# A change to a kernel

A Trainium2 kernel in Tile. Each change is traced through the code before it is run; then its result is given, and at the end why.

## The inputs

From the reference program:

~~~python
kernel_name = 'mk_seq_preln_d1_jaxref_r4_bfeaa9'
_drawn_inputs = setup_inputs
def setup_inputs(seed: int=0):
    np.random.seed(seed)
    _w = jnp.asarray
    def _L0_attn_setup():
        import jax, jax.numpy as jnp
        import numpy as np
        from jax import lax
        DIM = 256
        B, N = (4, 1024)
        def _rmsnorm(x, gamma):
            scale = jnp.asarray(x.shape[-1], x.dtype) ** 0.5
            norm = jnp.sqrt(jnp.sum(x * x, axis=-1, keepdims=True))
            return x / jnp.maximum(norm, 1e-12) * scale * gamma
        key = jax.random.key(seed)
        k1, k2 = jax.random.split(key)
        x = jax.random.normal(k1, (B, N, DIM), dtype=jnp.float32)
        w_qkva = jax.random.normal(k2, (3 * DIM, DIM), dtype=jnp.float32) * DIM ** (-0.5)
        gamma = jnp.ones((DIM,), dtype=jnp.float32)
        return {'x': x, 'w_qkva': w_qkva, 'gamma': gamma}
    _L0_attn_in = _L0_attn_setup()
    def _L0_ffn_setup():
        import jax, jax.numpy as jnp
        import numpy as np
        D_MODEL = 256
        HIDDEN = 1024
        NUM_ROUTED = 7
        TOP_K = 2
        def _swiglu(x_flat, wg, wu, wd):
            g = jnp.einsum('nd,edh->enh', x_flat, wg)
            u = jnp.einsum('nd,edh->enh', x_flat, wu)
            h = jax.nn.silu(g) * u
            return jnp.einsum('enh,ehd->end', h, wd)
        key = jax.random.key(seed)
        ks = jax.random.split(key, 8)
        s = 0.02
        return {'x': jax.random.normal(ks[0], (4, 512, D_MODEL), jnp.float32), 'router_w': jax.random.normal(ks[1], (NUM_ROUTED, D_MODEL), jnp.float32) * s, 'w_gate': jax.random.normal(ks[2], (NUM_ROUTED, D_MODEL, HIDDEN), jnp.float32) * s, 'w_up': jax.random.normal(ks[3], (NUM_ROUTED, D_MODEL, HIDDEN), jnp.float32) * s, 'w_down': jax.random.normal(ks[4], (NUM_ROUTED, HIDDEN, D_MODEL), jnp.float32) * s, 'sw_gate': jax.random.normal(ks[5], (1, D_MODEL, HIDDEN), jnp.float32) * s, 'sw_up': jax.random.normal(ks[6], (1, D_MODEL, HIDDEN), jnp.float32) * s, 'sw_down': jax.random.normal(ks[7], (1, HIDDEN, D_MODEL), jnp.float32) * s}
    _L0_ffn_in = _L0_ffn_setup()
    _d = {'L0_attn_x': _L0_attn_in['x'], 'L0_attn_w_qkva': _L0_attn_in['w_qkva'], 'L0_attn_gamma': _L0_attn_in['gamma'], 'L0_ffn_router_w': _L0_ffn_in['router_w'], 'L0_ffn_w_gate': _L0_ffn_in['w_gate'], 'L0_ffn_w_up': _L0_ffn_in['w_up'], 'L0_ffn_w_down': _L0_ffn_in['w_down'], 'L0_ffn_sw_gate': _L0_ffn_in['sw_gate'], 'L0_ffn_sw_up': _L0_ffn_in['sw_up'], 'L0_ffn_sw_down': _L0_ffn_in['sw_down']}
    _x0 = _d['L0_attn_x']
    _d['L0_attn_x'] = jax.random.normal(jax.random.fold_in(jax.random.key(seed), 1), (4, 1024, 256), dtype=_x0.dtype)
    del _x0
    return _d
def setup_inputs(seed=0):
    import zlib
    import numpy as np
    out = dict(_drawn_inputs(seed))
    spreads = {'L0_attn_gamma': (1.0, 0.2)}
    factors = {'L0_ffn_router_w': 4.691,
     'L0_ffn_w_gate': 3.991,
     'L0_ffn_w_up': 3.944,
     'L0_ffn_w_down': 3.948,
     'L0_ffn_sw_gate': 2.85,
     'L0_ffn_sw_up': 2.817,
     'L0_ffn_sw_down': 2.818}
    for name, (base, spread) in spreads.items():
        noise = np.random.default_rng([zlib.crc32(name.encode()), seed]).standard_normal(out[name].shape)
        drawn = base * np.exp(spread * noise) if base else spread * noise
        out[name] = jnp.asarray(drawn.astype(out[name].dtype))
    for name, factor in factors.items():
        out[name] = (out[name] * factor).astype(out[name].dtype)
    return out
~~~

## The kernel

This version passes the check below.

~~~python
from collections import deque
from contextlib import ExitStack
import concourse.bass as bass
import concourse.tile as tile
from concourse import mybir
from concourse.bass import ts
from concourse.masks import make_identity, make_upper_triangular
from concourse._compat import with_exitstack
FP = mybir.dt.float32
AF = mybir.ActivationFunctionType
ALU = mybir.AluOpType
AX = mybir.AxisListType
P = 128
LN_EPS = 1e-5
NORM2_MIN = 1e-24
@with_exitstack
def kernel_body(
    ctx: ExitStack,
    tc: tile.TileContext,
    x: bass.AP,
    w_qkva: bass.AP,
    gamma: bass.AP,
    router_w: bass.AP,
    w_gate: bass.AP,
    w_up: bass.AP,
    w_down: bass.AP,
    sw_gate: bass.AP,
    sw_up: bass.AP,
    sw_down: bass.AP,
    out: bass.AP,
):
    nc = tc.nc
    B, S, D = x.shape
    E, _, F = w_gate.shape
    ND = D // P
    NF = F // P
    NO = w_qkva.shape[0] // P
    TB = 512
    NT = TB // P
    BPB = S // TB
    NBLK = B * BPB
    NTILE = NBLK * NT
    EARLY = 5
    LAG = 4
    LA, NA = 512, 14
    LB, NB = 256, 5
    LC, NC = 128, 6
    NS = 1
    SLOTS = NA * LA + NB * LB + NC * LC
    NU = 2 * B * S // LC // 2
    places = [(b, j) for j in range(BPB) for b in range(B)]
    x_t = x.rearrange("b (j t p) d -> b j p t d", p=P, t=NT)
    out_t = out.rearrange("b (j t p) d -> b j p t d", p=P, t=NT)
    const = ctx.enter_context(tc.tile_pool(name="const", bufs=1))
    res = ctx.enter_context(tc.tile_pool(name="res", bufs=1))
    work = ctx.enter_context(tc.tile_pool(name="work", bufs=2))
    small = ctx.enter_context(tc.tile_pool(name="small", bufs=2))
    hp = ctx.enter_context(tc.tile_pool(name="hp", bufs=16))
    blk = ctx.enter_context(tc.tile_pool(name="blk", bufs=12))
    wp = ctx.enter_context(tc.tile_pool(name="wp", bufs=2))
    sp = ctx.enter_context(tc.tile_pool(name="sp", bufs=NF // 2))
    ps_mm = ctx.enter_context(tc.tile_pool(name="ps_mm", bufs=6, space=bass.MemoryType.PSUM))
    ps_o = ctx.enter_context(tc.tile_pool(name="ps_o", bufs=2, space=bass.MemoryType.PSUM))
    ordered = {mybir.EngineType.PE, mybir.EngineType.DVE, mybir.EngineType.Activation, mybir.EngineType.SP}
    ctx.enter_context(tc.manual_schedule(engines=ordered))
    xs = tc.dram_tile([SLOTS, D], FP, name="xs")
    ys = tc.dram_tile([SLOTS, D], FP, name="ys")
    FH = F // 2
    NP = NF // 2
    sums_of = tc.dram_tile([(E + 1) * NP, P, 4 * 2 * P], FP, name="sums_of")
    acc = [res.tile([P, NT, D], FP, tag=f"acc{s}", name=f"acc{s}") for s in range(NBLK)]
    xnT = [None] * NBLK
    full = [P, NTILE, E]
    oh = [res.tile(full, FP, tag=f"oh{k}", name=f"oh{k}") for k in range(2)]
    wt = [res.tile([P, NTILE], FP, tag=f"wt{k}", name=f"wt{k}") for k in range(2)]
    lg = res.tile(full, FP, tag="lg", name="lg")
    pre = res.tile(full, FP, tag="pre", name="pre")
    tot = res.tile([P, E, NTILE], FP, tag="tot", name="tot")
    mv2 = res.tile([P, NTILE, 2], FP, tag="mv2", name="mv2")
    roots = res.tile([P, NBLK + 2, 2 * NT], FP, tag="roots", name="roots")
    rstd = {}
    def load_x(s):
        b, j = places[s]
        nc.sync.dma_start(out=acc[s], in_=x_t[b, j])
    for t in range(NT):
        queue = nc.sync if t % 2 == 0 else nc.scalar
        queue.dma_start(out=acc[0][:, t, :], in_=x_t[0, 0][:, t, :])
    gam = const.tile([ND, P], FP, tag="gam", name="gam")
    nc.scalar.dma_start(out=gam, in_=gamma.rearrange("(c p) -> c p", p=P))
    wq = [blk.tile([P, NO // 2, D], FP, tag="blk", name=f"wq{k}") for k in range(2)]
    for k in range(2):
        nc.sync.dma_start(
            out=wq[k], in_=w_qkva.rearrange("(k o p) d -> k p o d", k=2, p=P)[k]
        )
    rw = work.tile([E, D], FP, tag="row", name="rw", bufs=8)
    nc.scalar.dma_start(out=rw, in_=router_w)
    for s in range(1, 4):
        load_x(s)
    def two_matrices(name, gate, up):
        t = wp.tile([P, 2, ND, F], FP, tag="wgu", name=f"wgu{name}")
        for k, w in enumerate((gate, up)):
            nc.sync.dma_start(out=t[:, k], in_=w.rearrange("(c p) f -> p c f", p=P))
        return t
    def third_matrix(name, down):
        t = wp.tile([P, NF, D], FP, tag="wd", name=f"wd{name}")
        nc.sync.dma_start(out=t, in_=down.rearrange("(c p) f -> p c f", p=P))
        return t
    shared = [two_matrices("_s", sw_gate[0], sw_up[0]), third_matrix("_s", sw_down[0])]
    for s in range(4, NBLK):
        load_x(s)
    ident = const.tile([P, P], FP, tag="ident", name="ident")
    make_identity(nc, ident)
    zero = const.tile([P, 1, D], FP, tag="zero", name="zero")
    nc.gpsimd.memset(zero, 0.0)
    zeros = nc.sync.dma_start(
        out=xs.rearrange("(p r) d -> p r d", p=P), in_=zero.to_broadcast([P, SLOTS // P, D])
    )
    nc.sync.dma_start(
        out=ys[SLOTS - (NC - NS) * LC :, :].rearrange("(p r) d -> p r d", p=P),
        in_=zero.to_broadcast([P, NC - NS, D]),
    )
    below = const.tile([P, P], FP, tag="below", name="below")
    make_upper_triangular(nc, below, val=1.0, diag=False)
    ones = const.tile([P, P], FP, tag="ones", name="ones")
    nc.gpsimd.memset(ones, 1.0)
    prio = const.tile([P, E], FP, tag="prio", name="prio")
    for e in range(E):
        nc.gpsimd.memset(prio[:, e : e + 1], float(E - e))
    step_i = const.tile([P, NU], mybir.dt.int32, tag="step_i", name="step_i")
    nc.gpsimd.iota(step_i, pattern=[[1, NU]], base=0, channel_multiplier=0)
    step = const.tile([P, NU], FP, tag="step", name="step")
    nc.gpsimd.tensor_copy(step, step_i)
    going = const.tile([P, E, NTILE], FP, tag="going", name="going")
    nc.gpsimd.memset(going, 1.0)
    nc.gpsimd.memset(going[:, :, 0:1], 0.0)
    def stats(s, mv, which):
        for t in range(NT):
            st = small.tile([P, 6], FP, tag="st", name=f"st{which}_{s}_{t}", bufs=4)
            nc.vector.bn_stats(st, acc[s][:, t, :])
            nc.vector.bn_aggr(mv[:, t, :], st)
    def normalized(s, t, mv, scale, which):
        xn = work.tile([P, D], FP, tag="row", name=f"xn{which}_{s}_{t}", bufs=8)
        nc.vector.tensor_scalar(
            xn, acc[s][:, t, :], mv[:, t, 0:1], scale[:, t : t + 1], ALU.subtract, ALU.mult
        )
        return xn
    def transposed(xn, s, which):
        dst = blk.tile([P, ND, TB], FP, tag="blk", name=f"T{which}_{s}")
        pts = [ps_mm.tile([P, TB], FP, tag="mm", name=f"pt{which}_{s}_{c}") for c in range(ND)]
        for t in range(NT):
            for c in range(ND):
                nc.tensor.transpose(pts[c][:, ts(t, P)], xn[t][:, ts(c, P)], ident)
        for c in range(ND):
            nc.scalar.copy(dst[:, c, :], pts[c])
        return dst
    xn1, hT, xn2, made, last = {}, {}, {}, {}, {}
    mv1 = {}
    def stats1(s):
        mv1[s] = small.tile([P, NT, 2], FP, tag="mv1", name=f"mv1_{s}", bufs=3)
        stats(s, mv1[s], 1)
    def norm(two, one):
        n = max(one - 2, 0) if one is not None else two
        root = roots[:, n if two is not None else NBLK + one]
        if two is not None:
            nc.vector.tensor_scalar_add(root[:, :NT], mv2[:, ts(two, NT), 1], LN_EPS)
        if one is not None:
            v = mv1[one][:, :, 1]
            nc.vector.tensor_scalar(root[:, NT:], v, LN_EPS, NORM2_MIN / D, ALU.add, ALU.mult)
            nc.vector.tensor_tensor(root[:, NT:], root[:, NT:], v, ALU.max)
        at = slice(0 if two is not None else NT, 2 * NT if one is not None else NT)
        nc.vector.reciprocal(root[:, at], root[:, at])
        nc.scalar.activation(root[:, at], root[:, at], AF.Sqrt)
        if two is not None:
            rstd[two] = root[:, :NT]
            mv = mv2[:, ts(two, NT), :]
            xn2[two] = [normalized(two, t, mv, rstd[two], 2) for t in range(NT)]
        if one is not None:
            xn1[one] = [normalized(one, t, mv1[one], root[:, NT:], 1) for t in range(NT)]
    def turn1(s):
        hT[s] = transposed(xn1.pop(s), s, 1)
    def qkva(s, c):
        b, j = places[s]
        ps = {}
        for k, part in ((2, "a"), (1, "kv"), (0, "q")):
            ps[part] = ps_mm.tile([P, TB], FP, tag="mm", name=f"{part}_{s}_{c}")
            for kc in range(ND):
                nc.tensor.matmul(
                    ps[part],
                    lhsT=wqT[:, kc, ts(k * ND + c, P)],
                    rhs=hT[s][:, kc, :],
                    start=(kc == 0),
                    stop=(kc == ND - 1),
                )
        a = hp.tile([P, TB], FP, tag="h", name=f"a_{s}_{c}")
        nc.scalar.activation(a, ps["a"], AF.Sigmoid)
        y = hp.tile([P, TB], FP, tag="h", name=f"y_{s}_{c}")
        nc.vector.tensor_tensor_scan(
            y, a, ps["kv"], 0.0 if j == 0 else last[b, c], ALU.mult, ALU.add
        )
        qy = hp.tile([P, TB], FP, tag="h", name=f"qy_{s}_{c}")
        nc.vector.tensor_mul(qy, ps["q"], y)
        if j + 1 < BPB:
            last[b, c] = const.tile([P, 1], FP, tag=f"last{b}_{c}", name=f"last{b}_{c}")
            nc.vector.tensor_copy(last[b, c], y[:, TB - 1 : TB])
        made[s, c] = qy
    def residual(s, c):
        qy = made.pop((s, c))
        pt = ps_o.tile([P, NT, P], FP, tag="o", name=f"pt_y{s}_{c}")
        for t in range(NT):
            nc.tensor.transpose(pt[:, t, :], qy[:, ts(t, P)], ident)
        nc.vector.tensor_add(acc[s][:, :, ts(c, P)], pt, acc[s][:, :, ts(c, P)])
    def stats2(s):
        stats(s, mv2[:, ts(s, NT), :], 2)
    def turn2(s):
        xnT[s] = transposed(xn2.pop(s), s, 2)
    def logits(s):
        pl = ps_o.tile([P, NT, E], FP, tag="o", name=f"pl_{s}")
        for t in range(NT):
            for c in range(ND):
                nc.tensor.matmul(
                    pl[:, t, :],
                    lhsT=xnT[s][:, c, ts(t, P)],
                    rhs=rwT[:, c, :],
                    start=(c == 0),
                    stop=(c == ND - 1),
                )
        nc.vector.tensor_copy(lg[:, ts(s, NT), :], pl)
    def weight_sums(e):
        w = shared[0] if e == E else two_matrices(f"_sum{e}", w_gate[e], w_up[e])
        kept = []
        for p in range(NP):
            t = sp.tile([P, 4, 2, P], FP, tag="s", name=f"s_sum{e}_{p}")
            lo, hi = ts(p, P), slice(FH + p * P, FH + (p + 1) * P)
            a11, a12 = w[:, :, 0, lo], w[:, :, 1, lo]
            a21, a22 = w[:, :, 0, hi], w[:, :, 1, hi]
            s1, s2, s3, s4 = (t[:, k] for k in range(4))
            nc.gpsimd.tensor_tensor(s1, a21, a22, ALU.add)
            nc.gpsimd.tensor_tensor(s3, a11, a21, ALU.subtract)
            nc.gpsimd.tensor_tensor(s2, s1, a11, ALU.subtract)
            nc.gpsimd.tensor_tensor(s4, a12, s2, ALU.subtract)
            nc.sync.dma_start(
                out=sums_of[e * NP + p], in_=t.rearrange("p k m f -> p (k m f)")
            )
            kept.append(t)
        return kept
    def route(g, first, n):
        at = slice(first, first + n)
        part = [P, n, E]
        prio_b = prio.unsqueeze(1).broadcast_to(part)
        def largest(logits, k):
            m = small.tile([P, n], FP, tag=f"m{k}", name=f"m{k}_{g}")
            nc.vector.tensor_reduce(m, logits, AX.X, ALU.max)
            hot = oh[k][:, at, :]
            nc.vector.tensor_tensor(hot, logits, m.unsqueeze(2).broadcast_to(part), ALU.is_equal)
            nc.vector.tensor_mul(hot, hot, prio_b)
            mp = small.tile([P, n], FP, tag=f"mp{k}", name=f"mp{k}_{g}")
            nc.vector.tensor_reduce(mp, hot, AX.X, ALU.max)
            nc.vector.tensor_tensor(hot, hot, mp.unsqueeze(2).broadcast_to(part), ALU.is_equal)
            return m, hot
        m1, oh1 = largest(lg[:, at, :], 0)
        rest = small.tile(part, FP, tag="rest", name=f"rest_{g}")
        nc.vector.scalar_tensor_tensor(rest, oh1, -3.0e38, lg[:, at, :], ALU.mult, ALU.add)
        yield
        m2, oh2 = largest(rest, 1)
        dm = small.tile([P, n], FP, tag="dm", name=f"dm_{g}")
        nc.vector.tensor_sub(dm, m1, m2)
        nc.scalar.activation(wt[0][:, at], dm, AF.Sigmoid)
        nc.scalar.activation(wt[1][:, at], dm, AF.Sigmoid, scale=-1.0)
        both = small.tile(part, FP, tag="both", name=f"both_{g}")
        nc.vector.tensor_add(both, oh1, oh2)
        yield
        yield
        for what, lhsT in (("pre", below), ("tot", ones)):
            ps = ps_o.tile(part, FP, tag="o", name=f"p{what}_{g}")
            nc.tensor.matmul(ps, lhsT=lhsT, rhs=both, start=True, stop=True)
            if what == "pre":
                nc.vector.tensor_copy(pre[:, at, :], ps)
            else:
                nc.vector.tensor_copy(tot[:, :, at].rearrange("p e t -> p t e"), ps)
    def row(name, shape=None):
        shape = shape or [P, E]
        if shape[0] == P and len(shape) == 3 and shape[1] * shape[2] > D // 4:
            return work.tile(shape, FP, tag="row", name=name, bufs=8)
        return small.tile(shape, FP, tag=name, name=name, bufs=1)
    def scan(name, src, keep, shape):
        flat = (lambda v: v.rearrange("p a b -> p (a b)")) if len(shape) == 3 else (lambda v: v)
        t = row(name, shape)
        nc.vector.tensor_tensor_scan(flat(t), flat(keep), flat(src), 0.0, ALU.mult, ALU.add)
        return t
    def over(name, n, size, first, k):
        bounds = row(f"{name}_b", [P, k])
        nc.vector.tensor_scalar(bounds, step[:, :k], float(size), float(first), ALU.mult, ALU.add)
        cmp = row(f"{name}_c", [P, E, k])
        nc.vector.tensor_tensor(
            cmp,
            n.unsqueeze(2).broadcast_to([P, E, k]),
            bounds.unsqueeze(1).broadcast_to([P, E, k]),
            ALU.is_gt,
        )
        r = row(name)
        nc.vector.tensor_reduce(r, cmp, AX.X, ALU.add)
        return r
    def owner(name, ends, k):
        cmp = row(f"{name}_c", [P, k, E])
        nc.vector.tensor_tensor(
            cmp,
            ends.unsqueeze(1).broadcast_to([P, k, E]),
            step[:, :k].unsqueeze(2).broadcast_to([P, k, E]),
            ALU.is_le,
        )
        r = row(name, [P, k])
        nc.vector.tensor_reduce(r, cmp, AX.X, ALU.add)
        nc.vector.tensor_scalar_min(r, r, float(E - 1))
        whole = small.tile([P, k], mybir.dt.int32, tag=f"{name}_i", name=f"{name}_i", bufs=1)
        nc.vector.tensor_copy(whole, r)
        return whole
    to, own = [], {}
    def places_of_tokens():
        upto = scan("upto", tot, going, [P, E, NTILE])
        count = row("count")
        nc.vector.tensor_copy(count, upto[:, :, NTILE - 1])
        c = over("c", count, LC, 0, NU)
        yield
        half_c = over("half_c", c, 2, 1, NU // 2)
        odd = row("odd")
        nc.vector.scalar_tensor_tensor(odd, half_c, -2.0, c, ALU.mult, ALU.add)
        nodd = row("nodd", [P, 1])
        nc.vector.tensor_reduce(nodd, odd, AX.X, ALU.add)
        nc.vector.tensor_scalar(nodd, nodd, E - 0.5, None, ALU.is_gt)
        nc.vector.tensor_add(c[:, E - 1 : E], c[:, E - 1 : E], nodd)
        yield
        def ends(name, v):
            e = scan(f"{name}_end", v, ones[:, :E], [P, E])
            s = row(f"{name}_start")
            nc.vector.tensor_sub(s, e, v)
            return s, e
        def granted(name, v, n, over=None):
            s, e = ends(f"{name}_want", v)
            if over is not None:
                nc.vector.tensor_scalar(s, s, over, None, ALU.add)
            g = row(name)
            nc.vector.tensor_scalar(g, s, -1.0, float(n), ALU.mult, ALU.add)
            nc.vector.tensor_scalar_max(g, g, 0.0)
            nc.vector.tensor_tensor(g, g, v, ALU.min)
            return g, e[:, E - 1 : E]
        fa = over("fa", c, 4, 3, NU // 4)
        three = row("three")
        nc.vector.scalar_tensor_tensor(three, fa, -4.0, c, ALU.mult, ALU.add)
        nc.vector.tensor_scalar(three, three, 2.5, None, ALU.is_gt)
        na, all_ = granted("na", fa, NA)
        more_, _ = granted("na3", three, NA, all_)
        nc.vector.tensor_add(na, na, more_)
        sa, ea = ends("na", na)
        left = row("left")
        nc.vector.scalar_tensor_tensor(left, na, -4.0, c, ALU.mult, ALU.add)
        nc.vector.tensor_scalar_max(left, left, 0.0)
        nb, _ = granted("nb", over("fb", left, 2, 1, NU // 2), NB)
        sb, eb = ends("nb", nb)
        yield
        last_ = row("last")
        nc.vector.scalar_tensor_tensor(last_, nb, -2.0, left, ALU.mult, ALU.add)
        sc, ec = ends("nc", last_)
        base = row("base")
        nc.vector.tensor_scalar_mul(base, sa, float(LA))
        bound = [row("bound0"), row("bound1")]
        nc.vector.tensor_scalar_mul(bound[0], na, float(LA))
        nc.vector.scalar_tensor_tensor(bound[1], nb, float(LB), bound[0], ALU.mult, ALU.add)
        shift = [row("shift0"), row("shift1")]
        at_b = row("at_b")
        nc.vector.tensor_scalar(at_b, sb, float(LB), float(NA * LA), ALU.mult, ALU.add)
        nc.vector.tensor_sub(at_b, at_b, bound[0])
        nc.vector.tensor_sub(shift[0], at_b, base)
        at_c = row("at_c")
        nc.vector.tensor_scalar(
            at_c, sc, float(LC), float(NA * LA + NB * LB), ALU.mult, ALU.add
        )
        nc.vector.tensor_sub(at_c, at_c, bound[1])
        nc.vector.tensor_sub(shift[1], at_c, at_b)
        yield
        def wide(v):
            return v.unsqueeze(1).broadcast_to(full)
        nc.vector.tensor_sub(upto, upto, tot)
        rank = row("rank", full)
        nc.vector.tensor_add(rank, pre, upto.rearrange("p e t -> p t e"))
        slot = row("slot", full)
        nc.vector.tensor_add(slot, rank, wide(base))
        for k in range(2):
            more = row("more", full)
            nc.vector.tensor_tensor(more, rank, wide(bound[k]), ALU.is_ge)
            nc.vector.tensor_mul(more, more, wide(shift[k]))
            nc.vector.tensor_add(slot, slot, more)
            if k == 0:
                yield
        for k in range(2):
            nc.vector.tensor_mul(oh[k], oh[k], slot)
            r = row(f"slot{k}", [P, NTILE])
            nc.vector.tensor_reduce(r, oh[k], AX.X, ALU.add)
            whole = res.tile([P, NTILE], mybir.dt.int32, tag=f"to{k}", name=f"to{k}")
            nc.vector.tensor_copy(whole, r)
            to.append(whole)
        yield
        own["a"] = owner("own_a", ea, NA)
        own["b"] = owner("own_b", eb, NB)
        own["c"] = owner("own_c", ec, NC)
        taken = small.tile([P, 1], mybir.dt.int32, tag="taken", name="taken", bufs=1)
        nc.vector.tensor_copy(taken, ec[:, E - 1 : E])
        own["taken"] = taken
    sent = []
    def behind(later, earlier):
        wait = mybir.DependencyInfo(mybir.DependencyClass.Sync, mybir.DependencyReason.DATA)
        tc.add_manual_dep(later.ins, earlier.ins.name, wait)
    def scatter(q):
        s, t = divmod(q, NT)
        xn = work.tile([P, D], FP, tag="row", name=f"xo_{q}", bufs=8)
        nc.vector.tensor_scalar(
            xn, acc[s][:, t, :], mv2[:, q, 0:1], rstd[s][:, t : t + 1], ALU.subtract, ALU.mult
        )
        for k in range(2):
            ins = nc.gpsimd.indirect_dma_start(
                out=xs,
                out_offset=bass.IndirectOffsetOnAxis(ap=to[k][:, q : q + 1], axis=0),
                in_=xn,
                in_offset=None,
            )
            tc.declare_no_dep(ins.ins, group="slots", reason="rows of different slots")
            tc.add_to_no_dep_group("slots", ins.ins)
            behind(ins, zeros)
            sent.append(ins)
        if t == NT - 1:
            scattered.add(s)
            sums_back(s)
    scattered, sums = set(), {}
    def sums_back(s):
        if s in scattered and s in sums:
            nc.vector.tensor_copy(acc[s], sums.pop(s))
    class Job:
        n = TB
        n_hidden, n_output = NF, NT
        turn_at = NF - 2
        out_after = range(NF)
        common = None
        def load_weights(self):
            pass
        def load_rows(self):
            pass
        def load_sums(self, p):
            pass
        def load_last(self):
            pass
        def turn(self):
            pass
        def end(self):
            pass
        def tile(self, pool, shape, tag, what):
            if self.common is None:
                return pool.tile(shape, FP, tag=tag, name=f"{what}{self.name}")
            if what not in self.common:
                self.common[what] = pool.tile(shape, FP, tag=tag, name=f"{what}_spare")
            return self.common[what]
        def hidden(self, f):
            n = self.n
            if f == 0:
                self.h = []
            ps = []
            for m, what in enumerate("gu"):
                ps.append(ps_mm.tile([P, TB], FP, tag="mm", name=f"{what}_{self.name}_{f}"))
                for c in range(ND):
                    nc.tensor.matmul(
                        ps[-1][:, :n],
                        lhsT=self.w[0][:, m, c, ts(f, P)],
                        rhs=self.x[:, c, :n],
                        start=(c == 0),
                        stop=(c == ND - 1),
                    )
            self.swiglu(*ps, f, n)
        def swiglu(self, pg, pu, f, n):
            sg = self.tile(hp, [P, TB], "h", f"sg{f}")
            nc.scalar.activation(sg[:, :n], pg[:, :n], AF.Silu)
            h = self.tile(hp, [P, TB], "h", f"h{f}")
            nc.vector.tensor_mul(h[:, :n], pu[:, :n], sg[:, :n])
            self.h.append(h)
        def output(self, t):
            po = ps_o.tile([P, D], FP, tag="o", name=f"o_{self.name}_{t}")
            for f in range(NF):
                nc.tensor.matmul(
                    po,
                    lhsT=self.h[f][:, ts(t, P)],
                    rhs=self.w[1][:, f, :],
                    start=(f == 0),
                    stop=(f == NF - 1),
                )
            self.take(po, t)
    class Shared(Job):
        def __init__(self, s):
            self.s, self.name, self.w = s, f"s{s}", shared
            if s == EARLY - 1:
                self.turn_at = self.n_hidden - 1
        x = property(lambda self: xnT[self.s])
        def swiglu(self, pg, pu, f, n):
            sg = hp.tile([P, TB], FP, tag="h", name=f"sg_{self.name}_{f}")
            nc.scalar.activation(sg, pg, AF.Sigmoid)
            nc.vector.tensor_mul(sg, pg, sg)
            h = hp.tile([P, TB], FP, tag="h", name=f"h_{self.name}_{f}")
            nc.vector.tensor_mul(h, pu, sg)
            self.h.append(h)
        def take(self, po, t):
            s = self.s
            if t == 0:
                self.sum = acc[s] if s in scattered else None
                if self.sum is None:
                    self.sum = blk.tile([P, NT, D], FP, tag="blk", name=f"sum{s}")
            nc.vector.tensor_add(self.sum[:, t, :], po, acc[s][:, t, :])
            if self.sum is not acc[s] and t == NT - 1:
                sums[s] = self.sum
                sums_back(s)
    class Big(Job):
        n_hidden, turn_at, out_after = 2 * NP, NP + 1, range(0, 2 * NP, 2)
        def token_sums(self):
            half = self.n // 2
            t = blk.tile([P, 4, TB // 2], FP, tag="blk", name=f"t_{self.name}")[:, :, :half]
            b11, b12 = self.x[:, 0, :half], self.x[:, 0, half : self.n]
            b21, b22 = self.x[:, 1, :half], self.x[:, 1, half : self.n]
            nc.vector.tensor_sub(t[:, 0], b12, b11)
            nc.vector.tensor_sub(t[:, 1], b22, t[:, 0])
            nc.vector.tensor_sub(t[:, 2], b22, b12)
            nc.vector.tensor_sub(t[:, 3], b21, t[:, 1])
            self.b = {"11": b11, "21": b21, "22": b22}
            self.b.update((f"t{k + 1}", t[:, k]) for k in range(4))
        def product(self, to, p, a, b, more=False):
            lo, hi = ts(p, P), slice(FH + p * P, FH + (p + 1) * P)
            for m in range(2):
                w = self.w[0][:, m]
                if a[0] == "s":
                    lhsT = self.sums_[p][:, int(a[1]) - 1, m]
                else:
                    lhsT = {"11": w[:, 0, lo], "12": w[:, 1, lo], "22": w[:, 1, hi]}[a]
                nc.tensor.matmul(
                    to[:, m, :],
                    lhsT=lhsT,
                    rhs=self.b[b],
                    start=not more and m == 0,
                    stop=True,
                    skip_group_check=True,
                )
        def bank(self, what, p):
            t = ps_mm.tile([P, 2, TB // 2], FP, tag="mm", name=f"{what}_{self.name}_{p}")
            return t[:, :, : self.n // 2]
        def row(self, what, p):
            t = hp.tile([P, 2, TB // 2], FP, tag="h", name=f"{what}_{self.name}_{p}")
            return t[:, :, : self.n // 2]
        def first(self, p):
            c11, s2t2 = self.bank("c11", p), self.bank("st", p)
            self.product(c11, p, "11", "11")
            self.product(s2t2, p, "s2", "t2")
            v = self.row("v", p)
            nc.scalar.copy(v, s2t2)
            nc.vector.tensor_add(v, c11, v)
            self.c11[p], self.v[p] = c11, v
        def hidden(self, k):
            p, second = divmod(k, 2)
            half, n = self.n // 2, self.n
            if k == 0:
                self.h, self.c11, self.v, self.part = [None] * NF, {}, {}, {}
                self.first(0)
            if not second:
                c12, c21 = self.bank("c12", p), self.bank("c21", p)
                self.product(c12, p, "s1", "t1")
                self.product(c21, p, "s3", "t3")
                lo, hi = (
                    blk.tile([P, 2, TB], FP, tag="blk", name=f"gu{r}_{self.name}_{p}")
                    for r in range(2)
                )
                w = self.row("w", p)
                nc.vector.tensor_add(w, c12, self.v[p])
                nc.vector.tensor_add(hi[:, :, half:n], c21, w)
                self.part[p] = c12, c21, lo, hi
                if p + 1 < NP:
                    self.first(p + 1)
                if p:
                    self.finish(p - 1)
            else:
                c12, c21, lo, hi = self.part[p]
                c11 = self.c11[p]
                self.product(c11, p, "12", "21", more=True)
                self.product(c12, p, "s4", "22", more=True)
                self.product(c21, p, "22", "t4", more=True)
                nc.scalar.copy(lo[:, :, :half], c11)
                nc.vector.tensor_add(lo[:, :, half:n], c12, self.v[p])
                nc.vector.tensor_add(hi[:, :, :half], c21, self.v[p])
                if p + 1 == NP:
                    self.finish(p)
        def finish(self, p):
            n = self.n
            for r, gu in enumerate(self.part.pop(p)[2:]):
                f = p + r * NP
                sg = hp.tile([P, TB], FP, tag="h", name=f"sg_{self.name}_{f}")
                self.silu(sg[:, :n], gu[:, 0, :n])
                h = hp.tile([P, TB], FP, tag="h", name=f"h_{self.name}_{f}")
                nc.vector.tensor_mul(h[:, :n], gu[:, 1, :n], sg[:, :n])
                self.h[f] = h
        def silu(self, to, g):
            nc.scalar.activation(to, g, AF.Silu)
        def sums_from(self, p, e):
            if p == 0:
                self.sums_ = []
            t = sp.tile([P, 4, 2, P], FP, tag="s", name=f"s_{self.name}_{p}")
            nc.sync.dma_start(out=t.rearrange("p k m f -> p (k m f)"), in_=e)
            self.sums_.append(t)
    class Late(Big):
        def __init__(self, s, before):
            self.s, self.name, self.before = s, f"s{s}", before
            if s == NBLK - 1:
                self.out_after = (2, 4, 6)
        x = property(lambda self: xnT[self.s])
        def load_weights(self):
            if self.before:
                self.w = self.before.w
            else:
                self.w = [two_matrices("_l", sw_gate[0], sw_up[0])]
        def load_sums(self, p):
            if self.before:
                self.sums_ = self.before.sums_
            else:
                self.sums_from(p, sums_of[E * NP + p])
        def load_last(self):
            if not self.before:
                self.w.append(third_matrix("_l", sw_down[0]))
        def turn(self):
            self.token_sums()
        def take(self, po, t):
            nc.vector.tensor_add(acc[self.s][:, t, :], po, acc[self.s][:, t, :])
            arrived(self.s, t)
    class Routed(Job):
        def __init__(self, name, kind, at, n, first):
            self.name, self.kind, self.at, self.n = f"_{name}", kind, at, n
            self.nt = self.n_output = n // P
            self.rows = slice(first, first + n)
            self.done = False
        def load_weights(self):
            own_ = own[self.kind]
            self.e = nc.sync.value_load(
                own_[0:1, self.at : self.at + 1], min_val=0, max_val=E - 1
            )
            w = self.tile(wp, [P, 2, ND, F], "wgu", "wgu")
            for m, matrix in enumerate((w_gate, w_up)):
                nc.sync.dma_start(
                    out=w[:, m],
                    in_=matrix[bass.ds(self.e, 1)].rearrange("e (c p) f -> p (e c) f", p=P),
                )
            self.w = [w]
        def load_rows(self):
            self.xr = self.tile(blk, [P, NT, D], "blk", "x")
            load = nc.sync.dma_start(
                out=self.xr[:, : self.nt, :],
                in_=xs[self.rows, :].rearrange("(p t) d -> p t d", t=self.nt),
            )
            if self is routed[0]:
                for ins in sent:
                    behind(load, ins)
        def load_last(self):
            wd = self.tile(wp, [P, NF, D], "wd", "wd")
            nc.sync.dma_start(
                out=wd, in_=w_down[bass.ds(self.e, 1)].rearrange("e (c p) f -> p (e c) f", p=P)
            )
            self.w.append(wd)
        def turn(self):
            self.x = self.tile(blk, [P, ND, TB], "blk", "xT")
            for c in range(ND):
                pt = ps_o.tile([P, TB], FP, tag="o", name=f"pt_x{self.name}_{c}")
                for t in range(self.nt):
                    nc.tensor.transpose(pt[:, ts(t, P)], self.xr[:, t, ts(c, P)], ident)
                nc.scalar.copy(self.x[:, c, : self.n], pt[:, : self.n])
        def take(self, po, t):
            if t == 0:
                self.y = self.tile(blk, [P, NT, D], "blk", "y")
            nc.scalar.copy(self.y[:, t, :], po)
        def end(self):
            nc.sync.dma_start(
                out=ys[self.rows, :].rearrange("(p t) d -> p t d", t=self.nt),
                in_=self.y[:, : self.nt, :],
            )
            self.done = True
    class Large(Routed, Big):
        def load_sums(self, p):
            at = sums_of[bass.ds(self.e * NP + p, 1)]
            self.sums_from(p, at.rearrange("e p r -> p (e r)"))
        def turn(self):
            super().turn()
            self.token_sums()
    class Small(Routed):
        n_hidden, turn_at = F // TB, F // TB - 1
        def __init__(self, *args):
            super().__init__(*args)
            self.n_output = 2
        def whole(self):
            self.load_rows()
            self.load_weights()
            self.load_last()
            self.turn()
            for f in range(self.n_hidden):
                self.hidden(f)
            for t in range(self.n_output):
                self.output(t)
            self.end()
        def hidden(self, f):
            if f == 0:
                self.h = []
            ps = []
            for m, what in enumerate("gu"):
                ps.append(ps_mm.tile([P, TB], FP, tag="mm", name=f"{what}_{self.name}_{f}"))
                for c in range(ND):
                    nc.tensor.matmul(
                        ps[-1],
                        lhsT=self.x[:, c, :P],
                        rhs=self.w[0][:, m, c, ts(f, TB)],
                        start=(c == 0),
                        stop=(c == ND - 1),
                    )
            self.swiglu(*ps, f, TB)
        def output(self, t):
            if t == 0:
                rows, self.h = self.h, []
                for k, h in enumerate(rows):
                    pt = ps_o.tile([P, TB], FP, tag="o", name=f"pt_h{self.name}_{k}")
                    for f in range(TB // P):
                        nc.tensor.transpose(pt[:, ts(f, P)], h[:, ts(f, P)], ident)
                    hT_ = self.tile(hp, [P, TB], "h", f"hT{k}")
                    nc.scalar.copy(hT_, pt)
                    self.h += [hT_[:, ts(f, P)] for f in range(TB // P)]
            else:
                super().output(0)
    def spare_blocks(jobs):
        taken = nc.values_load(own["taken"][0:1, 0:1], min_val=0, max_val=NC)
        with tc.If(taken > jobs[0].at, preferred_fallthrough_block=False):
            for job in jobs:
                job.whole()
    def pieces(jobs):
        before = None
        def load(job, after):
            after.load_rows()
            after.load_weights()
            if not isinstance(job, Big):
                for p in range(NP):
                    after.load_sums(p)
        for n, job in enumerate(jobs):
            after = jobs[n + 1] if n + 1 < len(jobs) else Job()
            if after is not routed[0] and job not in spare:
                load(job, after)
            left = before.n_output if before else 0
            for f in range(job.n_hidden):
                job.hidden(f)
                if f == job.turn_at:
                    after.turn()
                if isinstance(job, Big) and f % 2 and after is not routed[0]:
                    after.load_sums(f // 2)
                yield
                last_f = f + 1 == job.n_hidden
                while left and (last_f or f in job.out_after):
                    before.output(before.n_output - left)
                    left -= 1
                    if not left:
                        before.end()
                        if job in spare:
                            spare_blocks(spare[job])
                            load(job, after)
                        if after is not routed[0]:
                            after.load_last()
                    yield
                    if not last_f:
                        break
            if not before and after is not routed[0]:
                after.load_last()
            before = job
        for t in range(before.n_output):
            before.output(t)
            if t + 1 == before.n_output:
                before.end()
            yield
    def gather(q, k):
        yg = work.tile([P, D], FP, tag="row", name=f"yg{q}_{k}", bufs=8)
        nc.gpsimd.indirect_dma_start(
            out=yg,
            out_offset=None,
            in_=ys,
            in_offset=bass.IndirectOffsetOnAxis(ap=to[k][:, q : q + 1], axis=0),
        )
        return yg
    def add_rows(q):
        s, t = divmod(q, NT)
        for k in range(2):
            yg = gather(q, k)
            nc.vector.scalar_tensor_tensor(
                acc[s][:, t, :], yg, wt[k][:, q : q + 1], acc[s][:, t, :], ALU.mult, ALU.add
            )
    stats1(0)
    norm(None, 0)
    gamT = const.tile([P, ND], FP, tag="gamT", name="gamT")
    pt = ps_o.tile([P, TB], FP, tag="o", name="pt_gam")
    nc.tensor.transpose(pt[:, :ND], gam, ident[:ND, :ND])
    nc.scalar.copy(gamT, pt[:, :ND])
    wqT = const.tile([P, ND, NO * P], FP, tag="wqT", name="wqT")
    for o in range(0, NO, 3):
        for c in range(ND):
            pt = ps_mm.tile([P, TB], FP, tag="mm", name=f"pt_w{c}_{o}")
            for k in range(3):
                nc.tensor.transpose(pt[:, ts(k, P)], wq[o // 3][:, k, ts(c, P)], ident)
            nc.scalar.mul(wqT[:, c, o * P : (o + 3) * P], pt[:, : 3 * P], gamT[:, c : c + 1])
    turn1(0)
    rwT = const.tile([P, ND, E], FP, tag="rwT", name="rwT")
    for c in range(ND):
        pt = ps_o.tile([P, TB], FP, tag="o", name=f"pt_rw{c}")
        nc.tensor.transpose(pt[:, :E], rw[:, ts(c, P)], ident[:E, :E])
        nc.vector.tensor_copy(rwT[:, c, :], pt[:, :E])
    stats1(1)
    norm(None, 1)
    early = [Shared(s) for s in range(EARLY)]
    late = []
    for s in range(EARLY, NBLK):
        late.append(Late(s, late[-1] if late else None))
    a = [Large(f"a{k}", "a", k, LA, k * LA) for k in range(NA)]
    b = [Routed(f"b{k}", "b", k, LB, NA * LA + k * LB) for k in range(NB)]
    c = [Small(f"c{k}", "c", k, LC, NA * LA + NB * LB + k * LC) for k in range(NC)]
    tiles = {}
    c, rest = c[:NS], c[NS:]
    for job in rest:
        job.common = tiles
    spare = {b[0]: rest[:2], b[1]: rest[2:]}
    routed = [*c, b[0]]
    routed += [x for pair in zip(b[1:], a) for x in pair] + a[NB - 1 :]
    work_left = pieces(early + routed + late)
    def fill(n):
        for _ in range(n):
            next(work_left)
            next(routing, None)
    def drain():
        for _ in routing:
            next(work_left)
    groups = {4: (0, 4 * NT), 7: (4 * NT, 3 * NT), NBLK: (7 * NT, NT)}
    routing = iter(())
    for s in range(NBLK + 1):
        if s < NBLK:
            qkva(s, 0)
        else:
            fill(2)
        if s > 0:
            turn2(s - 1)
        if s < NBLK:
            qkva(s, 1)
        else:
            fill(1)
        if s > 0:
            logits(s - 1)
        if s in groups:
            drain()
            routing = route(s, *groups[s])
        if s < NBLK:
            residual(s, 0)
        if s + 1 < NBLK:
            turn1(s + 1)
        if s + 2 < NBLK:
            stats1(s + 2)
        if 1 < s < NBLK:
            fill(1)
        if s < NBLK:
            residual(s, 1)
            stats2(s)
            norm(s, s + 2 if s + 2 < NBLK else None)
        if 1 < s < NBLK:
            fill(1)
        if s < NBLK:
            kept = weight_sums(s)
    drain()
    routing = places_of_tokens()
    drain()
    routed[0].load_weights()
    routed[0].load_last()
    for q in range(NTILE):
        scatter(q)
        if q % 8:
            fill(1)
    routed[0].load_rows()
    due = {(s, t): 2 if s >= EARLY else 1 for s in range(NBLK) for t in range(NT)}
    def arrived(s, t):
        due[s, t] -= 1
        b, j = places[s]
        if s == NBLK - 1:
            if not due[s, t]:
                nc.sync.dma_start(out=out_t[b, j][:, t, :], in_=acc[s][:, t, :])
        elif not any(due[s, k] for k in range(NT)):
            nc.sync.dma_start(out=out_t[b, j], in_=acc[s])
    waiting = deque(range(NTILE))
    n = 0
    for _ in work_left:
        if not routed[-1].done:
            continue
        n += 1
        if n > LAG:
            for _ in range(2 if n % 8 == 0 else 1):
                if waiting:
                    q = waiting.popleft()
                    add_rows(q)
                    arrived(*divmod(q, NT))
    while waiting:
        q = waiting.popleft()
        add_rows(q)
        arrived(*divmod(q, NT))
_INS = [
    "L0_attn_x",
    "L0_attn_w_qkva",
    "L0_attn_gamma",
    "L0_ffn_router_w",
    "L0_ffn_w_gate",
    "L0_ffn_w_up",
    "L0_ffn_w_down",
    "L0_ffn_sw_gate",
    "L0_ffn_sw_up",
    "L0_ffn_sw_down",
]
_OUTS = [((4, 1024, 256), "float32")]
def kernel(**inputs):
    import numpy as _np
    import concourse.bacc as _bacc
    import concourse.tile as _tile
    from concourse import mybir as _mybir
    from concourse.bass_utils import run_bass_kernel_spmd as _run
    nc = _bacc.Bacc("TRN2", target_bir_lowering=False, num_devices=1)
    arrays, args = {}, []
    for name in _INS:
        a = _np.ascontiguousarray(inputs[name])
        arrays[f"in_{name}_dram"] = a
        args.append(nc.dram_tensor(f"in_{name}_dram", a.shape, _mybir.dt.from_np(a.dtype), kind="ExternalInput").ap())
    for i, (shape, dtype) in enumerate(_OUTS):
        dt = _mybir.dt.from_np(_np.dtype(dtype))
        args.append(nc.dram_tensor(f"out_{i}_dram", shape, dt, kind="ExternalOutput").ap())
    with _tile.TileContext(nc) as tc:
        kernel_body(tc, *args)
    r = _run(nc, [arrays], core_ids=[0])
    got = tuple(r.results[0][f"out_{i}_dram"] for i in range(len(_OUTS)))
    return got[0]
~~~

## The check

Each version is built for the chip and then run in the instruction-level simulator with its race detector on. The run must end, and the outputs must be finite and agree with the reference within bounds. A version can fail by a data race, a semaphore race, a deadlock, NaN or inf, wrong values, a read of memory that it has not written, or a refusal by the build. The simulator fills memory that was never written with NaN and refuses most reads of bytes that still belong to an earlier tile. Tile gives a tile its slot at its first write; tiles of one tag take their slots in the order in which the code first writes them, while other ready work may be reordered; a deadlock over slots is found when the kernel is built.

## Change 1, to the kernel above

~~~diff
--- before.py
+++ after.py
@@ -609,6 +609,8 @@
     class Late(Big):
         def __init__(self, s, before):
             self.s, self.name, self.before = s, f"s{s}", before
+            if not before:
+                self.out_after = range(4)
             if s == NBLK - 1:
                 self.out_after = (2, 4, 6)
         x = property(lambda self: xnT[self.s])
@@ -724,7 +726,8 @@
                     pt = ps_o.tile([P, TB], FP, tag="o", name=f"pt_h{self.name}_{k}")
                     for f in range(TB // P):
                         nc.tensor.transpose(pt[:, ts(f, P)], h[:, ts(f, P)], ident)
-                    hT_ = self.tile(hp, [P, TB], "h", f"hT{k}")
+                    what = f"hT{k}" if self.common is None else f"sg{k}"
+                    hT_ = self.tile(hp, [P, TB], "h", what)
                     nc.scalar.copy(hT_, pt)
                     self.h += [hT_[:, ts(f, P)] for f in range(TB // P)]
             else:
@@ -744,7 +747,7 @@
                     after.load_sums(p)
         for n, job in enumerate(jobs):
             after = jobs[n + 1] if n + 1 < len(jobs) else Job()
-            if after is not routed[0] and job not in spare:
+            if after is not routed[0]:
                 load(job, after)
             left = before.n_output if before else 0
             for f in range(job.n_hidden):
@@ -760,9 +763,9 @@
                     left -= 1
                     if not left:
                         before.end()
-                        if job in spare:
-                            spare_blocks(spare[job])
-                            load(job, after)
+                        if before is routed[-1]:
+                            for jobs_ in rest[:2], rest[2:]:
+                                spare_blocks(jobs_)
                         if after is not routed[0]:
                             after.load_last()
                     yield
@@ -824,9 +827,7 @@
     c, rest = c[:NS], c[NS:]
     for job in rest:
         job.common = tiles
-    spare = {b[0]: rest[:2], b[1]: rest[2:]}
-    routed = [*c, b[0]]
-    routed += [x for pair in zip(b[1:], a) for x in pair] + a[NB - 1 :]
+    routed = [x for pair in zip(c + b, a) for x in pair] + a[NS + NB :]
     work_left = pieces(early + routed + late)
     def fill(n):
         for _ in range(n):
~~~

### Trace

1. The hunks in order.
 - `Late.__init__`: the first late job, s=5, gets `out_after = range(4)`. This moves the outputs of the job before it (`ps_o` tag "o", the `y` tile).
 - `Small.output`: a spare job's `hT{k}` becomes the common tile `sg{k}` (pool `hp`, tag "h").
 - `pieces`, first place: `load(job, after)` no longer skips jobs in `spare`.
 - `pieces`, second place: both spare groups run after `before.end()` when `before is routed[-1]`.
 - Job list: `spare` goes; `routed` becomes c0,a0,b0,a1,b1,a2,b2,a3,b3,a4,b4,a5,a6..a13. Tags touched are wgu, wd, s, blk, h, mm and o; DRAM rows are in `xs` and `ys`.

2. Names and list. `zip(c + b, a)` with c cut to one job gives 6 pairs, and `a[NS + NB :]` is a[6:], so all 14 a, 5 b and 1 c appear once. `rest` is bound in `kernel_body` before `pieces` first runs. No use of `spare` is left. `routed[0]` is still c0, and `routed[-1]` is a13 as before.

3. Outputs at late0. a13 has `n_output` 4, so left=4. f=0,1,2,3 are in range(4), one output each with a break, and at f=3 left is 0. Then `before.end()` stores a13's rows and sets `done`, both spare groups follow, and only then does the yield come. The main loop calls `gather` only once `routed[-1].done` holds after a yield, and with `n > LAG`. So every spare store into `ys` is traced before the first gather, and Tile makes the read after write on `ys`. If a branch is not taken, those rows still hold the zeros stored at the start.

4. Is c0→a0 a legal new neighbour? At the start of c0, `load(c0, a0)` reads a0's rows of `xs`. Only `routed[0].load_rows` carries `behind(load, ins)`. That load is issued on SP, which is in the ordered set, before the generator reaches c0: early4's f=7 already calls `routed[0].turn()`, which needs `self.xr`. SP has thus waited for all 64 scatters before it issues a0's load. This is a wait in the issuing queue, not an assumed completion order, so it holds.

5. a0's sums. c0 is not `Big`, so `load` calls `load_sums` for p=0..3: four "s" tiles in a pool of 4. The earlier holders, from `weight_sums(7)`, have their last access in their store to `sums_of`, issued earlier on SP. The read of `sums_of` by a register offset follows those stores in the trace. Later, a0's tile p is last read at f=2p+1, as with a0 behind b1 before.

6. Tag wgu, 2 slots. The order is _s, the sum tiles in turn, c0, a0, b0, ..., a13, _l, spare. a0 needs the slot of _s, last read by early4's hidden steps, all traced before c0 starts, and by `weight_sums(7)` on the Pool engine, earlier still. b0 takes c0's slot at the start of a0, after c0's two hidden steps. The spare tile takes a13's slot, free since a13's f=7. late1 and late2 reuse `before.w`. No circular wait appears.

7. Tag wd, 2 slots: _s, c0, a0, ..., a13, _l, spare. a0's `load_last` comes in c0's f=1, when early4's remaining outputs are done, so _s is free. _l is loaded in a13 after a12's outputs. The spare wd follows a13's fourth output, so it takes a13's slot. `after.load_last()` for late1 does nothing, since it has a `before`.

8. Tag blk, 12 slots, at the spares. Live: xnT of 5,6,7 (3); late0's `t_` (1); lo and hi of p=1 (2); a13's `y` until its store ends (1); spare x, xT, y (3). That is 10. At f=4, p=2 adds two, while a13's `y` and the spare tiles go as their accesses end. In a0 at f=4: xnT 3, xT, t, two lo/hi pairs and b0's x make 10, with c0's `y` stored after f=2. Both fit.

9. Tag h, 16 slots. Peak in late0 at f=2: a13's eight h, v1, v2, w, one sg, two h: 14. At the spare blocks a13's h are done; late0 keeps v2, h[0] and h[4], and the spare jobs add sg0,h0,sg1,h1, seven in all.

10. Does `sg{k}` as the transposed tile lose data? `n_hidden` is 2, so `swiglu` has created sg0 and sg1 under those names with the same [128,512] shape. The product `h` has read `sg` on VectorE before `output(0)` copies `pt` into it on ScalarE. What is transposed is `rows`, the h0 and h1 tiles, not sg. Tile tracks the write after read, and again when the next spare job's Silu overwrites sg0 after the output matmuls. Both k=0 and k=1 are separate tiles, so `self.h` has 8 distinct slices.

11. PSUM across the branch. At f=2 `self.first(p + 1)` opened c11 of p=2, and it is continued with `more=True` only at f=5. Could the spare matmuls clear its bits? The Trainium skill's PSUM page limits a `first_mm` clear to the output's own 2 KiB bank and written quadrants. c11[2] holds one of six mm slots, since its last access is at f=5; the spare jobs take two at a time from the other five. c11[1], c12 and c21 were evacuated in f=3. The partial sum survives.

12. Both groups now run back to back with shared tiles: group one tests taken > 1, group two taken > 3 (`jobs[0].at`). Every job rewrites x, wgu, wd, xT, sg, h and y (only y[:,0,:] is stored, as nt=1) before reading them, so skipping either branch leaves nothing unwritten to be read. `own["taken"]` has its own tag with bufs=1, so it is intact this late.

13. Results at the end. late0 onward adds into acc[5..7] while gathers add into acc[0..7]; both are VectorE accesses to tracked tiles, and `due` still counts two arrivals for late blocks and one for early ones. Every block is computed before its rows are gathered.

14. Weighing: no step leaves a fault. The riskiest new access is the c11[2] bank left part-summed across the two branches, closed by its later `more=True` product keeping the slot live. Next is the gather of spare rows, closed by the spare calls standing before the yield that follows `before.end()`. The forecast is a pass, with leftover doubt about the builder's treatment of tiles live across a branch.

Verdict before the run: it passes the check (chance of passing: 83 in 100).

### Result

The version deadlocked.

~~~text
DeadlockException: Deadlock detected!
Tile g__c1_0_6630 (needed by I-6606, BassTileConditionalBlock from kernel.py::737) is waiting for a slot of tag 'mm' of pool 'ps_mm' (bufs=6); only 1 of that tag's slots is held (by c11_s5_2_6545), but this control-flow block can't start until as many are free as its body uses.
If the tiles on a line above must be live at the same time, raise bufs= for their tag or give some of them another tag.
  line 936, in kernel: with _tile.TileContext(nc) as tc:
~~~

## Trying a fix

The message says the block of I-6606 cannot start, for `g__c1_0_6630`, until as many `mm` slots are free as its body uses; `c11_s5_2_6545` holds one of 6. A group's two jobs write 2 × 2 × 2 = 8 `mm` tiles, so the block likely wants all six. In late0, `first(p + 1)` opens c11[2] at f=2 and `hidden(5)` closes it; the change's call at f=3 falls between. Step 11 wrongly counts two slots at a time. Every f below 7 leaves some c11 open, so the blocks belong after f=7. Delaying a13's last output to f=7 instead would have 8+7+1+1 = 17 `h` tiles live in code order, against 16 slots. The gathers must then wait for `rest[-1].done`, since a13 is done at f=3.

~~~diff
--- before.py
+++ after.py
@@ -764,7 +764,4 @@
                     if not left:
                         before.end()
-                        if before is routed[-1]:
-                            for jobs_ in rest[:2], rest[2:]:
-                                spare_blocks(jobs_)
                         if after is not routed[0]:
                             after.load_last()
@@ -774,4 +771,7 @@
             if not before and after is not routed[0]:
                 after.load_last()
+            if before is routed[-1]:
+                for jobs_ in rest[:2], rest[2:]:
+                    spare_blocks(jobs_)
             before = job
         for t in range(before.n_output):
@@ -893,5 +893,5 @@
     n = 0
     for _ in work_left:
-        if not routed[-1].done:
+        if not rest[-1].done:
             continue
         n += 1
~~~

After late0's f=7 every `mm` tile has been evacuated and late1 has opened none, so both blocks can start. Held then are eight `h` tiles plus four spare ones, of 16; `blk` holds xnT of 6 and 7, late1's sums and three spare tiles, of 12. The spare weights take a13's slots. Gathers are traced after the last spare store. A rule on other tags at the block is the remaining doubt; a pass is likely. Chance of passing: 86 in 100.

The patched version passed the check.

The run confirms that the builder can place both blocks after late0's f=7, and that the check passes with gathers waiting for `rest[-1].done`; its output does not show whether either branch was taken. Only the first group has two jobs and eight `mm` tiles: the second, `rest[2:]`, has three jobs and 12 tiles. Neither the patch's separate hunks nor the rejected variant with 17 `h` tiles was tried alone, and nothing was run on a chip. The patch cures the fault and keeps the new job order. It gives up the blocks' place right behind a13's store, and the first gather moves from late0's f=7 to late1's f=2.

## Why change 1 failed

Tile schedules a `tc.If` body as one discrete unit, so here the six `mm` slots that the body uses must be free together at its start. The reader that would free the held bank is issued after the block, and the block waits for that slot: a cycle. In the original kernel the blocks ran inside b0 and b1, plain Routed jobs whose `hidden` leaves no bank open.

On a chip. The build stops while the instructions are being ordered, so no program exists and nothing reaches a chip.

The trace in hindsight. Step 11 assumed that slots inside a `tc.If` are handed out as the body writes its tiles, as in straight code. It then asked whether the partial sum survives, and step 14 then called the held slot the thing that closes the risk. It was the fault. Setting the `mm` slots that the whole body uses, six for its eight tiles, against the five free ones would have raised it.

Step 8's two counts hold in code order, but neither is the fullest point of tag blk: in a7 at f=6, xnT 3, xT, t, two lo/hi pairs, a6's `y` and a8's xT and t make 12, which just fits, as it did in the original kernel. The patched version leaves that point alone and passed. Step 9's peak of 14 is one too high in code order: `w` is last read before v2 is written, so 13 are live together, which fits as well.

To carry over. When a change moves a conditional block to a new place, or makes a tile live across one, list every tile live across that place by tag, and check, for a block whose own tiles hold no slot yet, that each tag still has as many slots free as the whole body uses. A single bank opened ahead by a software-pipelined job can be enough to block it.
